# A change to a kernel

A Trainium2 kernel in Tile. Each change is traced through the code before it is run; then its result is given, and at the end why.

## The reference

~~~python
import numpy as np
import jax
import jax.numpy as jnp
def _softmax(x, axis=-1):
    return jax.nn.softmax(x, axis=axis)
def _gelu(x):
    return jax.nn.gelu(x, approximate=True)
def _silu(x):
    return jax.nn.silu(x)
def _sigmoid(x):
    return jax.nn.sigmoid(x)
def _layernorm(x, axis=-1, eps=1e-5):
    m = jnp.mean(x, axis=axis, keepdims=True)
    v = jnp.var(x, axis=axis, keepdims=True)
    return (x - m) / jnp.sqrt(v + eps)
def _scatter_add(tgt, idx, src, axis=0):
    return tgt.at[idx].add(src)
def _segment_sum(src, seg, n):
    return jax.ops.segment_sum(src, seg, n)
kernel_name = 'mk_rec_standalone_d1_rec_572006'
def setup_inputs(seed: int = 0):
    np.random.seed(seed)
    _w = jnp.asarray
    def _rec_inputs():
        import jax
        import jax.numpy as jnp
        _rk = jax.random.key(seed)
        r_x = -0.000520686 + 1.00062 * jax.random.normal(jax.random.fold_in(_rk, 1), (1024, 512), jnp.float32)
        return r_x
    r_x = _rec_inputs()
    def _L0_rec_setup():
        import jax, jax.numpy as jnp
        import numpy as np
        FEATURE_SIZE = 512
        MODEL_SIZE = 512
        EMBEDDING_SIZE = 64
        BATCH = 4096
        key = jax.random.key(seed)
        k_x, k_w, k_lw, k_lb = jax.random.split(key, 4)
        x = jax.random.normal(k_x, (BATCH, FEATURE_SIZE), dtype=jnp.float32)
        weight = jax.random.uniform(k_w, (EMBEDDING_SIZE, FEATURE_SIZE, MODEL_SIZE), dtype=jnp.float32)
        bound = 1.0 / np.sqrt(FEATURE_SIZE)
        lin_w = jax.random.uniform(k_lw, (MODEL_SIZE, FEATURE_SIZE), dtype=jnp.float32, minval=-bound, maxval=bound)
        lin_b = jax.random.uniform(k_lb, (MODEL_SIZE,), dtype=jnp.float32, minval=-bound, maxval=bound)
        return {'x': x, 'weight': weight, 'lin_w': lin_w, 'lin_b': lin_b}
    _L0_rec_all = _L0_rec_setup()
    _L0_rec_in = {k: v for k, v in _L0_rec_all.items() if k in ('weight', 'lin_w', 'lin_b', )}
    del _L0_rec_all
    return {
        "r_x": r_x,
        "L0_rec_weight": _L0_rec_in["weight"],
        "L0_rec_lin_w": _L0_rec_in["lin_w"],
        "L0_rec_lin_b": _L0_rec_in["lin_b"],
    }
def reference(r_x, L0_rec_weight, L0_rec_lin_w, L0_rec_lin_b):
    import jax
    import jax.numpy as jnp
    def _L0_rec_ref(x, weight, lin_w, lin_b):
        import jax, jax.numpy as jnp
        import numpy as np
        FEATURE_SIZE = 512
        MODEL_SIZE = 512
        EMBEDDING_SIZE = 64
        BATCH = 4096
        out_lin = x @ lin_w.T + lin_b
        xv = jnp.einsum('bf,efm->bem', x, weight)
        zp = jnp.einsum('bf,efm->bem', jnp.square(x), jnp.square(weight))
        interaction = 0.5 * jnp.sum(jnp.square(xv) - zp, axis=1)
        return out_lin + interaction
    y = _L0_rec_ref(r_x, L0_rec_weight, L0_rec_lin_w, L0_rec_lin_b)
    return y
~~~

## The kernel

This version passes the check below.

~~~python
from contextlib import ExitStack
import concourse.bass as bass
import concourse.tile as tile
from concourse import mybir
from concourse.bass import ts
from concourse._compat import with_exitstack
F32 = mybir.dt.float32
AF = mybir.ActivationFunctionType
ALU = mybir.AluOpType
class Stream:
    def __init__(self):
        self.items = []
    def at(self, t, fn):
        self.items.append((t, len(self.items), fn))
    def run(self):
        for _, _, fn in sorted(self.items, key=lambda v: v[:2]):
            fn()
@with_exitstack
def kernel_body(
    ctx: ExitStack,
    tc: tile.TileContext,
    x: bass.AP,
    weight: bass.AP,
    lin_wT: bass.AP,
    lin_b: bass.AP,
    out: bass.AP,
):
    nc = tc.nc
    _, _, _, Q = x.shape
    E, F, M = weight.shape
    P = 128
    NK = F // P
    HM = M // 2
    BK = 2 * HM
    const = ctx.enter_context(tc.tile_pool(name="const", bufs=1))
    wpool = ctx.enter_context(tc.tile_pool(name="wpool", bufs=4))
    topool = ctx.enter_context(tc.tile_pool(name="topool", bufs=3))
    tipool = ctx.enter_context(tc.tile_pool(name="tipool", bufs=3))
    w2pool = ctx.enter_context(tc.tile_pool(name="w2pool", bufs=2))
    spool = ctx.enter_context(tc.tile_pool(name="spool", bufs=3))
    zpool = ctx.enter_context(tc.tile_pool(name="zpool", bufs=6))
    psum = ctx.enter_context(
        tc.tile_pool(name="psum", bufs=3, space=bass.MemoryType.PSUM)
    )
    SLOT = {"1": 0, "2": 1, "4": 2, "5": 3, "6": 4, "7": 5, "3": 6}
    xs = const.tile([P, 7, 7, Q], F32, tag="xs", name="xs")
    w2_sum = const.tile([P, NK, M], F32, tag="w2_sum", name="w2_sum")
    acc = [
        const.tile([P, 4, BK], F32, tag=f"acc{r}", name=f"acc{r}") for r in range(2)
    ]
    def xsl(i, o):
        return xs[:, SLOT[i], SLOT[o], :]
    st = Stream()
    raw_sb = zpool.tile([P, 7, Q], F32, tag="z", name="raw_sb")
    a21_sb = w2pool.tile([P, 4, Q], F32, tag="w2", name="a21_sb")
    lw_sb = wpool.tile([P, NK, M], F32, tag="w", name="lw_sb")
    lw_src = lin_wT.rearrange("(p k) m -> p k m", k=NK)
    BLOCK = {"1": (0, 0), "2": (0, 1), "4": (1, 1)}
    a21 = {i: raw_sb[:, n, :] for n, i in enumerate("124")}
    a21 |= {i: a21_sb[:, n, :] for n, i in enumerate("5673")}
    A21 = raw_sb[:, 3:7, :]
    def load_x(r, kk, *parts):
        src = x[:, 2 * r + kk]
        for w in parts:
            if (r, kk) == (1, 0):
                nc.sync.dma_start(A21[:, w], src[:, w])
                continue
            (i,) = (i for i, rk in BLOCK.items() if rk == (r, kk))
            dst = a21[i] if w == 3 else xs[:, SLOT[i], w]
            nc.sync.dma_start(dst, src[:, w])
    load_x(0, 0, 0, 3, slice(1, 3))
    load_x(0, 1, slice(0, 3), 3)
    load_x(1, 0, slice(0, 4))
    load_x(1, 1, slice(0, 3), 3)
    for k in (slice(0, 1), slice(1, 2), slice(2, 4)):
        nc.scalar.dma_start(lw_sb[:, k], lw_src[:, k])
    def quarter(r, kk, n):
        w = slice(0, 3) if n is None else n
        for i, rk in BLOCK.items():
            if rk == (r, kk):
                return a21[i] if n == 3 else xs[:, SLOT[i], w, :]
        return A21[:, w, :]
    def outer_x(i):
        if i in BLOCK:
            return []
        def put(n):
            w = slice(0, 3) if n is None else n
            def of(o):
                return a21[o] if n == 3 else xs[:, SLOT[o], w, :]
            def src(r, kk):
                return quarter(r, kk, n)
            if i == "5":
                nc.vector.tensor_add(of(i), src(1, 0), src(1, 1))
            elif i == "6":
                nc.vector.tensor_sub(of(i), of("5"), src(0, 0))
            elif i == "7":
                nc.vector.tensor_sub(of(i), src(0, 0), src(1, 0))
            else:
                nc.vector.tensor_sub(of(i), src(0, 1), of("6"))
        return [lambda: put(None), lambda: put(3)]
    def inner_x(i):
        add, sub = nc.vector.tensor_add, nc.vector.tensor_sub
        return [
            lambda: add(xsl(i, "5"), a21[i], xsl(i, "4")),
            lambda: sub(xsl(i, "6"), xsl(i, "5"), xsl(i, "1")),
            lambda: sub(xsl(i, "7"), xsl(i, "1"), a21[i]),
            lambda: sub(xsl(i, "3"), xsl(i, "2"), xsl(i, "6")),
        ]
    A21_SUMS = zpool.tile([P, 4, Q], F32, tag="z", name="A21_sums")
    LT = [tipool.tile([P, 4, HM], F32, tag="ti", name=f"lt{kk}") for kk in range(2)]
    LIN = {}
    def spin():
        one = nc.const_aps.tensor(1.0, [P, BK], mybir.dt.bfloat16)
        zero = nc.const_aps.tensor(0.0, [P, BK], F32)
        for n in range(3):
            ps = psum.tile([P, BK], F32, tag="y", name=f"y_spin{n}", bufs=3)
            nc.tensor.matmul(ps, one[:, 0:P], one, start=True, stop=True)
        for _ in range(2):
            nc.tensor.matmul(ps, zero[:, 0:P], zero, start=True, stop=True)
    def lin(kk):
        order = [(s, j, l) for s in range(2) for j in range(2) for l in range(2)]
        if kk == 0:
            order.sort(key=lambda o: o[2])
        for s, j, l in order:
            n = 2 * s + j
            if kk == 0 and l == 0:
                tag = "xxvv"[n]
                LIN[n] = psum.tile(
                    [P, M], F32, tag=tag, name=f"lin{n}", bufs=2 if tag == "x" else 3
                )
            nc.tensor.matmul(
                LIN[n],
                quarter(0, kk, (0, 1, 3, 2)[2 * s + l])[:, ts(j, P)],
                lw_sb[:, 2 * kk + l, :],
                start=(kk == 0 and l == 0),
                stop=(kk == 1 and l == 1),
            )
    def lin_out(n):
        s, j = n // 2, n % 2
        nc.scalar.activation(
            acc[0][:, 2 * s : 2 * s + 2, ts(j, HM)],
            LIN[n].rearrange("p (u c) -> p u c", u=2),
            AF.Copy,
            scale=2.0,
        )
    def lin_x(kk, o):
        if kk == 1:
            return xsl("4", o)
        return A21[:, SLOT[o]] if o in "124" else A21_SUMS[:, "5673".index(o)]
    def a21_sums():
        add, sub = nc.vector.tensor_add, nc.vector.tensor_sub
        def of(o):
            return lin_x(0, o)
        return [
            lambda: add(of("5"), A21[:, 3], of("4")),
            lambda: sub(of("6"), of("5"), of("1")),
            lambda: sub(of("7"), of("1"), A21[:, 3]),
            lambda: sub(of("3"), of("2"), of("6")),
        ]
    def lin_p(o, bank, first):
        def fn():
            if o == "1":
                for n in "xvy":
                    LIN[n] = psum.tile(
                        [P, BK], F32, tag=n, name=f"{n}_lin", bufs=2 if n == "x" else 3
                    )
                for n in ("s5", "s2"):
                    LIN[n] = spool.tile([P, BK], F32, tag=n, name=f"{n}_lin")
            for kk in range(2):
                for j in range(2):
                    nc.tensor.matmul(
                        LIN[bank][:, ts(j, HM)],
                        lin_x(kk, o)[:, ts(j, P)],
                        operand_b(lw_sb[:, ts(kk, 2)], LT[kk], o),
                        start=(first and kk == 0 and j == 0),
                        stop=True,
                        skip_group_check=True,
                    )
        return fn
    def twice(bank, dst):
        def fn():
            o = LIN[dst] if dst in ("s5", "s2") else acc[1][:, dst]
            nc.scalar.activation(o, LIN[bank], AF.Copy, scale=2.0)
        return fn
    def lin_join(bank, s, blk):
        def fn():
            nc.vector.scalar_tensor_tensor(
                acc[1][:, blk], LIN[bank], 2.0, LIN[s], ALU.mult, ALU.add
            )
        return fn
    st.at(-40, spin)
    for kk in range(2):
        st.at(-30 + 8 * kk, lambda kk=kk: lin(kk))
        st.at(-30 + kk, lambda kk=kk: sums_t(LT[kk], lw_sb[:, ts(kk, 2)]))
    for n in range(4):
        st.at(-20 + 2 * n, lambda n=n: lin_out(n))
    for t, fn in (
        (-14, lin_p("1", "x", True)),
        (-13.5, lambda: nc.scalar.copy(LIN["y"], LIN["x"])),
        (-12, lin_p("5", "v", True)),
        (-11.5, twice("v", "s5")),
        (-10, lin_p("6", "y", False)),
        (-9.5, twice("y", "s2")),
        (-8, lin_p("2", "x", False)),
        (-7.5, twice("x", 0)),
        (-6, lin_p("7", "y", False)),
        (-5.5, lin_join("y", "s5", 3)),
        (-4, lin_p("3", "v", False)),
        (-3.5, lin_join("v", "s2", 1)),
        (-2, lin_p("4", "y", False)),
        (-1.5, twice("y", 2)),
    ):
        st.at(t, fn)
    W = {}
    def load_w(q):
        for v in range(2):
            W[q, v] = wpool.tile([P, NK, M], F32, tag="w", name=f"w{q}_{v}")
        src = [weight[2 * q + v].rearrange("(p k) m -> p k m", k=NK) for v in range(2)]
        if q == 0:
            for kk, queue in enumerate((nc.scalar, nc.sync)):
                for v in range(2):
                    queue.dma_start(W[q, v][:, ts(kk, 2)], src[v][:, ts(kk, 2)])
        else:
            for v in range(2):
                nc.sync.dma_start(W[q, v], src[v])
    def w_block(q, kk, v):
        return W[q, v][:, 2 * kk : 2 * kk + 2, :]
    TO = {}
    def outer_t(q, i):
        B11, B12 = w_block(q, 0, 0), w_block(q, 0, 1)
        B21, B22 = w_block(q, 1, 0), w_block(q, 1, 1)
        t = topool.tile([P, 2, M], F32, tag="to", name=f"to{q}_{i}")
        TO[q, i] = t
        a, b = {
            "5": lambda: (B12, B11),
            "6": lambda: (B22, TO[q, "5"]),
            "7": lambda: (B22, B12),
            "4": lambda: (B21, TO[q, "6"]),
        }[i]()
        nc.gpsimd.tensor_sub(t, a, b)
    def outer_b(q, i):
        if i in "123":
            return w_block(q, *{"1": (0, 0), "2": (1, 0), "3": (1, 1)}[i])
        return TO[q, i]
    TI = {}
    def sums_t(t, b):
        nc.gpsimd.tensor_sub(
            t[:, 0:2, :],
            b[:, :, HM:M],
            b.rearrange("p l m -> p (l m)")[:, 0:M].rearrange(
                "p (u c) -> p u c", u=2
            ),
        )
        nc.gpsimd.tensor_sub(t[:, 2, :], b[:, 1, HM:M], t[:, 0, :])
        nc.gpsimd.tensor_sub(t[:, 3, :], b[:, 1, 0:HM], t[:, 2, :])
    def inner_t(q, i):
        TI[q, i] = tipool.tile([P, 4, HM], F32, tag="ti", name=f"ti{q}_{i}")
        sums_t(TI[q, i], outer_b(q, i))
    def operand_b(b, t, o):
        return {
            "1": lambda: b[:, 0, 0:HM],
            "2": lambda: b[:, 1, 0:HM],
            "3": lambda: b[:, 1, HM:M],
            "5": lambda: t[:, 0, :],
            "7": lambda: t[:, 1, :],
            "6": lambda: t[:, 2, :],
            "4": lambda: t[:, 3, :],
        }[o]()
    def product(ps, q, i, o, start):
        rhs = operand_b(outer_b(q, i), TI[q, i], o)
        for j in range(2):
            nc.tensor.matmul(
                ps[:, ts(j, HM)],
                xsl(i, o)[:, ts(j, P)],
                rhs,
                start=(start and j == 0),
                stop=True,
                skip_group_check=True,
            )
    Z = {}
    def block_product(t0, q, i, sums):
        (addend, name), *more = sums
        d = {}
        def p(o, bank, start):
            def fn():
                product(d[bank], q, i, o, start)
            return fn
        def p1():
            for n in "xvy":
                d[n] = psum.tile(
                    [P, BK], F32, tag=n, name=f"{n}{q}_{i}", bufs=2 if n == "x" else 3
                )
            for n in ("s5", "s2"):
                d[n] = spool.tile([P, BK], F32, tag=n, name=f"{n}_{q}_{i}")
            for n in (name, *(m[1] for m in more)):
                if (q, n) not in Z:
                    Z[q, n] = zpool.tile([P, 4, BK], F32, tag="z", name=f"z{q}_{n}")
            p("1", "x", True)()
        def out_of(bank, dst, blk):
            def fn():
                if addend is None and dst is not None:
                    nc.scalar.copy(d[dst], d[bank])
                elif addend is None and not more:
                    nc.scalar.copy(Z[q, name][:, blk], d[bank])
                elif addend is not None:
                    o = Z[q, name][:, blk] if dst is None else d[dst]
                    nc.vector.tensor_add(o, d[bank], Z[q, addend][:, blk])
                for a, n, _ in more if dst is None else ():
                    nc.vector.tensor_add(Z[q, n][:, blk], d[bank], Z[q, a][:, blk])
            return fn
        def rest(engine, blk):
            def fn():
                for _, n, by in more:
                    z = [Z[q, m][:, blk] for m in (n, name, by)]
                    engine.tensor_add(*z)
            return fn
        def join(bank, s, blk):
            def fn():
                nc.vector.tensor_add(Z[q, name][:, blk], d[bank], d[s])
            return fn
        st.at(t0 + 0, p1)
        st.at(t0 + 0.5, lambda: nc.scalar.copy(d["y"], d["x"]))
        st.at(t0 + 2, p("5", "v", True))
        st.at(t0 + 2.5, out_of("v", "s5", 3))
        st.at(t0 + 4, p("6", "y", False))
        st.at(t0 + 4.5, out_of("y", "s2", 1))
        st.at(t0 + 6, p("2", "x", False))
        st.at(t0 + 6.5, out_of("x", None, 0))
        st.at(t0 + 8, p("7", "y", False))
        st.at(t0 + 8.5, join("y", "s5", 3))
        st.at(t0 + 10, p("3", "v", False))
        st.at(t0 + 10.5, join("v", "s2", 1))
        st.at(t0 + 12, p("4", "y", False))
        st.at(t0 + 12.5, out_of("y", None, 2))
        if i == "5":
            st.at(t0 + 9.6, rest(nc.vector, 3))
            st.at(t0 + 11.6, rest(nc.vector, 1))
        elif more:
            st.at(t0 + 11.6, rest(nc.gpsimd, slice(1, 4, 2)))
    def squares(t, q, name, r, wait=5):
        def sq():
            z = Z[q, name]
            for h in range(2):
                o = z[:, ts(h, 2)]
                nc.scalar.activation(o, o, AF.Square)
        st.at(t, sq)
        st.at(
            t + wait,
            lambda: nc.gpsimd.dma_start(acc[r], Z[q, name], accum_op=ALU.add),
        )
    def w_squares(t, q, v):
        first = q == 0 and v == 0
        def sq():
            w2 = w2_sum
            if not first:
                w2 = w2pool.tile([P, NK, M], F32, tag="w2", name=f"w2_{q}_{v}")
                Z[q, "w2", v] = w2
            for h in range(2):
                nc.scalar.activation(
                    w2[:, ts(h, 2)], W[q, v][:, ts(h, 2)], AF.Square
                )
        st.at(t, sq)
        if not first:
            st.at(
                t + 5,
                lambda: nc.gpsimd.dma_start(w2_sum, Z[q, "w2", v], accum_op=ALU.add),
            )
    ORDER = "1265734"
    SUMS = {
        "1": [(None, "z1")],
        "2": [("z1", "c11")],
        "6": [("z1", "z2")],
        "5": [(None, "z5"), ("z2", "z4", "z2")],
        "7": [("z2", "z3"), ("z4", "z5", "z5")],
        "3": [("z4", "c12")],
        "4": [("z3", "c21")],
    }
    NQ = E // 2
    for q in range(NQ):
        g0 = 49 * q
        st.at(-100 if q == 0 else g0 - 48.8, lambda q=q: load_w(q))
        for n, i in enumerate(ORDER):
            t0 = g0 + 7 * n
            lead = t0 - 7.5
            if i == "6":
                st.at(lead - 8, lambda q=q: outer_t(q, "5"))
                st.at(lead - 4, lambda q=q: outer_t(q, "6"))
            if i == "7":
                st.at(lead - 4, lambda q=q: outer_t(q, "7"))
            if i == "4":
                st.at(lead - 1, lambda q=q: outer_t(q, "4"))
            st.at(lead, lambda q=q, i=i: inner_t(q, i))
            block_product(t0, q, i, SUMS[i])
            if i == "2":
                squares(t0 + 14.6, q, "c11", 0)
            if i == "7":
                squares(t0 + 14.6, q, "z5", 1)
            if i == "3":
                squares(t0 + 14.6, q, "c12", 0, 5 if q < NQ - 1 else 4)
            if i == "4":
                if q < NQ - 1:
                    squares(t0 + 14.6, q, "c21", 1)
                else:
                    squares(t0 + 12.65, q, "c21", 1, 1)
        for v in range(2):
            w_squares(g0 + 14.6 + 14 * v, q, v)
    for sums, t in (
        (inner_x("1"), -29),
        (inner_x("2"), -22),
        (a21_sums(), -20),
        (inner_x("4"), -18),
        *((outer_x(m) + inner_x(m), t) for m, t in zip("5673", (-16, -5, -3, -1))),
    ):
        for n, fn in enumerate(sums):
            st.at(t + 0.1 * n, fn)
    g = 49 * NQ
    h = g - 49
    XQ, SX, TW = [], {}, {}
    bias = const.tile([P, M], F32, tag="bias", name="bias")
    def load_xq():
        for r in range(2):
            XQ.append(wpool.tile([P, 2, 4, Q], F32, tag="w", name=f"xq{r}"))
            nc.sync.dma_start(XQ[r], x[:, ts(r, 2)])
        nc.sync.dma_start(bias, lin_b.partition_broadcast(P))
    def square_xq(r, kk):
        nc.scalar.activation(XQ[r][:, kk], XQ[r][:, kk], AF.Square)
    def last_x(i):
        if i in BLOCK:
            r, kk = BLOCK[i]
            return XQ[r][:, kk]
        return SX[i]
    def last_sx(i):
        if i in "57":
            SX["tile" + i] = w2pool.tile([P, 2, 4, Q], F32, tag="w2", name=f"sx{i}")
        SX[i] = SX["tile5" if i in "56" else "tile7"][:, "5673".index(i) % 2]
        a21, a22 = XQ[1][:, 0], XQ[1][:, 1]
        if i == "5":
            nc.gpsimd.tensor_add(SX[i], a21, a22)
        elif i == "6":
            nc.gpsimd.tensor_sub(SX[i], SX["5"], last_x("1"))
        elif i == "7":
            nc.gpsimd.tensor_sub(SX[i], last_x("1"), a21)
        else:
            nc.gpsimd.tensor_sub(SX[i], last_x("2"), SX["6"])
    def last_b(kk, u):
        return w2_sum[:, ts(kk, 2), ts(u, HM)]
    def last_tw(i):
        if i in "57":
            TW["tile" + i] = topool.tile([P, 2, 2, HM], F32, tag="to", name=f"tw{i}")
        TW[i] = TW["tile5" if i in "56" else "tile7"][:, "5674".index(i) % 2]
        a, b = {
            "5": lambda: (last_b(0, 1), last_b(0, 0)),
            "6": lambda: (last_b(1, 1), TW["5"]),
            "7": lambda: (last_b(1, 1), last_b(0, 1)),
            "4": lambda: (last_b(1, 0), TW["6"]),
        }[i]()
        nc.gpsimd.tensor_sub(TW[i], a, b)
    def last_w(i):
        if i in "123":
            return last_b(*{"1": (0, 0), "2": (1, 0), "3": (1, 1)}[i])
        return TW[i]
    def last_product(ps, i, s, start):
        for j in range(2):
            for l in range(2):
                nc.tensor.matmul(
                    ps[:, ts(j, HM)],
                    last_x(i)[:, (0, 1, 3, 2)[2 * s + l], ts(j, P)],
                    last_w(i)[:, l, :],
                    start=(start and j == 0 and l == 0),
                    stop=True,
                    skip_group_check=True,
                )
    out_dst = out.rearrange("(r s j p) (u c) -> r s p u j c", r=2, s=2, j=2, u=2)
    L = {}
    def last_banks(s):
        for n in "xvy":
            L[n, s] = psum.tile(
                [P, BK], F32, tag=n, name=f"{n}_last{s}", bufs=2 if n == "x" else 3
            )
        L["o", s] = zpool.tile([P, 2, 2, BK], F32, tag="z", name=f"o_last{s}")
        L["t", s] = zpool.tile([P, 2, 2, BK], F32, tag="z", name=f"t_last{s}")
    def blk(n, s, b):
        return L[n, s][:, b // 2, b % 2]
    def last_p(i, bank, s, start):
        return lambda: last_product(L[bank, s], i, s, start)
    def last_t(s, r):
        for u in range(2):
            nc.vector.scalar_tensor_tensor(
                L["t", s][:, r, u].rearrange("p (j c) -> p j c", j=2),
                acc[r][:, 2 * s + u].rearrange("p (j c) -> p j c", j=2),
                0.5,
                bias[:, ts(u, HM)].unsqueeze(1).broadcast_to([P, 2, HM]),
                ALU.mult,
                ALU.add,
            )
    def scaled(bank, s, b):
        return lambda: nc.scalar.activation(
            blk("o", s, b), L[bank, s], AF.Copy, scale=-0.5
        )
    def minus_half(bank, s, b, addend):
        def fn():
            a = blk(addend, s, b)
            nc.vector.scalar_tensor_tensor(
                blk("o", s, b), L[bank, s], -0.5, a, ALU.mult, ALU.add
            )
        return fn
    def store(s, b):
        r, u = b // 2, b % 2
        nc.sync.dma_start(
            out_dst[r, s, :, u], blk("o", s, b).rearrange("p (j c) -> p j c", j=2)
        )
    def add_t(s, b):
        nc.vector.tensor_add(blk("o", s, b), blk("o", s, b), blk("t", s, b))
    st.at(g - 48.8, load_xq)
    for t, r, kk in ((30.6, 1, 0), (30.7, 1, 1), (35.6, 0, 0), (35.7, 0, 1)):
        st.at(h + t, lambda r=r, kk=kk: square_xq(r, kk))
    for i, t in zip("5673", (37, 40, 41, 54.7)):
        st.at(h + t, lambda i=i: last_sx(i))
    for i, t in zip("5674", (47.7, 47.8, 54.8, 54.9)):
        st.at(h + t, lambda i=i: last_tw(i))
    for s, ks in ((0, (0, 3.2, 5.2, 6, 7, 8, 9)), (1, (10, 12, 14, 16, 18, 20, 22))):
        k1, k5, k6, k2, k7, k3, k4 = (g + k for k in ks)
        st.at(k1 - 0.1, lambda s=s: last_banks(s))
        st.at(k1, last_p("1", "x", s, True))
        st.at(k1 + 0.5, lambda s=s: nc.scalar.copy(L["y", s], L["x", s]))
        st.at(k5, last_p("5", "v", s, True))
        st.at(k5 + 0.5, scaled("v", s, 3))
        st.at(k6, last_p("6", "y", s, False))
        st.at(k6 + 0.5, scaled("y", s, 1))
        st.at(k2, last_p("2", "x", s, False))
        st.at(k7, last_p("7", "y", s, False))
        st.at(k7 + 0.5, minus_half("y", s, 3, "o"))
        st.at(k3, last_p("3", "v", s, False))
        st.at(k3 + 0.5, minus_half("v", s, 1, "o"))
        st.at(k4, last_p("4", "y", s, False))
        if s == 0:
            st.at(k2 + 0.5, scaled("x", s, 0))
            st.at(k4 + 0.5, scaled("y", s, 2))
        else:
            st.at(k2 + 0.5, minus_half("x", s, 0, "t"))
            st.at(k4 + 0.5, minus_half("y", s, 2, "t"))
            for b, k in ((0, k2), (3, k7), (1, k3), (2, k4)):
                st.at(k + 0.6, lambda b=b: store(1, b))
    for r, t in ((0, 11), (1, 13)):
        st.at(g + t, lambda r=r: last_t(0, r))
        st.at(g + t + 0.1, lambda r=r: last_t(1, r))
        for u in range(2):
            st.at(g + t + 0.2, lambda b=2 * r + u: add_t(0, b))
            st.at(g + t + 0.2, lambda b=2 * r + u: store(0, b))
    for b in (3, 1):
        st.at(g + 15, lambda b=b: add_t(1, b))
    with tc.manual_schedule():
        st.run()
def kernel(r_x, L0_rec_weight, L0_rec_lin_w, L0_rec_lin_b):
    import numpy as np
    import concourse.bacc as bacc
    from concourse.bass_utils import run_bass_kernel_spmd
    B, F = np.shape(r_x)
    xb = np.asarray(r_x).reshape(2, 2, B // 4, F // 4, 2, 2)
    xb = xb.transpose(3, 0, 4, 1, 5, 2).reshape(F // 4, 4, 4, B // 4)
    xb = xb[:, :, [0, 1, 3, 2]]
    arrays = {
        "x": np.ascontiguousarray(xb),
        "weight": np.ascontiguousarray(L0_rec_weight),
        "lin_wT": np.ascontiguousarray(np.asarray(L0_rec_lin_w).T),
        "lin_b": np.ascontiguousarray(L0_rec_lin_b),
    }
    nc = bacc.Bacc("TRN2", target_bir_lowering=False, num_devices=1)
    args = [
        nc.dram_tensor(n, a.shape, F32, kind="ExternalInput").ap()
        for n, a in arrays.items()
    ]
    shape = (B, arrays["lin_wT"].shape[1])
    args.append(nc.dram_tensor("out", shape, F32, kind="ExternalOutput").ap())
    with tile.TileContext(nc) as tc:
        kernel_body(tc, *args)
    r = run_bass_kernel_spmd(nc, [arrays], core_ids=[0])
    return r.results[0]["out"]
~~~

## The check

Each version is built for the chip and then run in the instruction-level simulator with its race detector on. The run must end, and the outputs must be finite and agree with the reference within bounds. A version can fail by a data race, a semaphore race, a deadlock, NaN or inf, wrong values, a read of memory that it has not written, or a refusal by the build. The simulator fills memory that was never written with NaN and refuses most reads of bytes that still belong to an earlier tile. Tile gives a tile its slot at its first write; tiles of one tag take their slots in the order in which the code first writes them, while other ready work may be reordered; a deadlock over slots is found when the kernel is built.

## Change 1, to the kernel above

~~~diff
--- before.py
+++ after.py
@@ -80,7 +80,7 @@
             if rk == (r, kk):
                 return a21[i] if n == 3 else xs[:, SLOT[i], w, :]
         return A21[:, w, :]
-    def outer_x(i):
+    def outer_x(i, eng=nc.vector):
         if i in BLOCK:
             return []
         def put(n):
@@ -90,16 +90,16 @@
             def src(r, kk):
                 return quarter(r, kk, n)
             if i == "5":
-                nc.vector.tensor_add(of(i), src(1, 0), src(1, 1))
+                eng.tensor_add(of(i), src(1, 0), src(1, 1))
             elif i == "6":
-                nc.vector.tensor_sub(of(i), of("5"), src(0, 0))
+                eng.tensor_sub(of(i), of("5"), src(0, 0))
             elif i == "7":
-                nc.vector.tensor_sub(of(i), src(0, 0), src(1, 0))
+                eng.tensor_sub(of(i), src(0, 0), src(1, 0))
             else:
-                nc.vector.tensor_sub(of(i), src(0, 1), of("6"))
+                eng.tensor_sub(of(i), src(0, 1), of("6"))
         return [lambda: put(None), lambda: put(3)]
-    def inner_x(i):
-        add, sub = nc.vector.tensor_add, nc.vector.tensor_sub
+    def inner_x(i, eng=nc.vector):
+        add, sub = eng.tensor_add, eng.tensor_sub
         return [
             lambda: add(xsl(i, "5"), a21[i], xsl(i, "4")),
             lambda: sub(xsl(i, "6"), xsl(i, "5"), xsl(i, "1")),
@@ -107,7 +107,8 @@
             lambda: sub(xsl(i, "3"), xsl(i, "2"), xsl(i, "6")),
         ]
     A21_SUMS = zpool.tile([P, 4, Q], F32, tag="z", name="A21_sums")
-    LT = [tipool.tile([P, 4, HM], F32, tag="ti", name=f"lt{kk}") for kk in range(2)]
+    lt_sb = zpool.tile([P, 2, 4, HM], F32, tag="z", name="lt_sb")
+    LT = [lt_sb[:, kk] for kk in range(2)]
     LIN = {}
     def spin():
         one = nc.const_aps.tensor(1.0, [P, BK], mybir.dt.bfloat16)
@@ -115,8 +116,10 @@
         for n in range(3):
             ps = psum.tile([P, BK], F32, tag="y", name=f"y_spin{n}", bufs=3)
             nc.tensor.matmul(ps, one[:, 0:P], one, start=True, stop=True)
-        for _ in range(2):
-            nc.tensor.matmul(ps, zero[:, 0:P], zero, start=True, stop=True)
+        for n in (BK, HM):
+            nc.tensor.matmul(
+                ps[:, 0:n], zero[:, 0:P], zero[:, 0:n], start=True, stop=True
+            )
     def lin(kk):
         order = [(s, j, l) for s in range(2) for j in range(2) for l in range(2)]
         if kk == 0:
@@ -343,7 +346,14 @@
             for h in range(2):
                 o = z[:, ts(h, 2)]
                 nc.scalar.activation(o, o, AF.Square)
+        def add(h):
+            z = Z[q, name][:, ts(h, 2)]
+            nc.vector.tensor_add(acc[r][:, ts(h, 2)], acc[r][:, ts(h, 2)], z)
         st.at(t, sq)
+        if wait is None:
+            for h in range(2):
+                st.at(t + 3, lambda h=h: add(h))
+            return
         st.at(
             t + wait,
             lambda: nc.gpsimd.dma_start(acc[r], Z[q, name], accum_op=ALU.add),
@@ -401,7 +411,7 @@
                 if q < NQ - 1:
                     squares(t0 + 14.6, q, "c21", 1)
                 else:
-                    squares(t0 + 12.65, q, "c21", 1, 1)
+                    squares(t0 + 12.65, q, "c21", 1, None)
         for v in range(2):
             w_squares(g0 + 14.6 + 14 * v, q, v)
     for sums, t in (
@@ -409,10 +419,12 @@
         (inner_x("2"), -22),
         (a21_sums(), -20),
         (inner_x("4"), -18),
-        *((outer_x(m) + inner_x(m), t) for m, t in zip("5673", (-16, -5, -3, -1))),
+        *((outer_x(m) + inner_x(m), t) for m, t in zip("567", (-16, -5, -3))),
     ):
         for n, fn in enumerate(sums):
             st.at(t + 0.1 * n, fn)
+    for n, fn in enumerate(outer_x("3", nc.gpsimd) + inner_x("3", nc.gpsimd)):
+        st.at(14 + n, fn)
     g = 49 * NQ
     h = g - 49
     XQ, SX, TW = [], {}, {}
@@ -541,14 +553,13 @@
             st.at(k4 + 0.5, minus_half("y", s, 2, "t"))
             for b, k in ((0, k2), (3, k7), (1, k3), (2, k4)):
                 st.at(k + 0.6, lambda b=b: store(1, b))
-    for r, t in ((0, 11), (1, 13)):
-        st.at(g + t, lambda r=r: last_t(0, r))
-        st.at(g + t + 0.1, lambda r=r: last_t(1, r))
-        for u in range(2):
-            st.at(g + t + 0.2, lambda b=2 * r + u: add_t(0, b))
-            st.at(g + t + 0.2, lambda b=2 * r + u: store(0, b))
+    for t, q, r in ((11, 0, 0), (11.1, 1, 0), (13, 1, 1), (18.7, 0, 1)):
+        st.at(g + t, lambda q=q, r=r: last_t(q, r))
+    for t, b in ((11.2, 0), (11.2, 1), (18.8, 2), (18.8, 3)):
+        st.at(g + t, lambda b=b: add_t(0, b))
+        st.at(g + t, lambda b=b: store(0, b))
     for b in (3, 1):
-        st.at(g + 15, lambda b=b: add_t(1, b))
+        st.at(g + 13.1, lambda b=b: add_t(1, b))
     with tc.manual_schedule():
         st.run()
 def kernel(r_x, L0_rec_weight, L0_rec_lin_w, L0_rec_lin_b):
~~~

### Trace

1. The diff, hunk by hunk.
 - `outer_x` and `inner_x` gain an `eng` parameter, default `nc.vector`. They touch xs, raw_sb and a21_sb.
 - `LT` becomes two views of `lt_sb`, [P,2,4,HM], pool zpool tag "z". It leaves tipool tag "ti".
 - `spin`: the two fp32 matmuls write `ps[:, 0:n]` for n = 512 and 256, PSUM tag "y".
 - `squares` gets a path for `wait is None`: two vector adds into acc[r] at t+3, and no accumulating DMA.
 - The last c21 takes that path.
 - The x sums of "3" move from -1 to 14..19, on gpsimd.
 - `last_t`, `add_t(0,·)` and `store(0,·)` get new times: 11, 11.1, 13, 18.7, and 11.2, 18.8.
 - `add_t(1, b)` for b = 3, 1 moves from g+15 to g+13.1.

2. Engine parameter. `nc = tc.nc` is bound before both defs, so the default resolves. The "3" ops on gpsimd are fp32 add and sub on SBUF only (xs, raw_sb, a21_sb), and no PSUM operand enters. The Trainium skill page on PSUM bars gpsimd from PSUM alone. The operands are legal.

3. Are the "3" sums in time? With ORDER "1265734", "3" has n=5, so t0=35 for q=0 and its first product is at 35. The six ops sit at 14, 15 (outer) and 16, 17, 18, 19 (inner). The outer ops' sources are xs slot "2" columns 0:3, raw_sb[:,1], xs slot "6" and a21["6"], where "6" was computed from -5. `sub(xsl(i, "3"), xsl(i, "2"), xsl(i, "6"))` at 19 follows op 17, which writes inner "6". No reader of outer slot "3" comes before 35. The producers precede the readers, and the cross-engine waits are generated by Tile.

4. Do the longer lives block a slot? a21_sb (tag "w2", 2 bufs) is last read at 18. The first w2 square tile, w2_0_1, is written at 14.6+14=28.6, and it has the second slot anyway. raw_sb (tag "z") is last read at 15. The z first writes run raw_sb, lt_sb (-30), A21_sums (-20), z0_z1 (6.5), c11 (13.5), z2 (20.5): six tiles in six bufs. The seventh, z4 at 27.5, needs a release. lt_sb ends at -2, A21_sums ends with the -2 block at the latest, and raw_sb ends at 15. Every release stands earlier in the stream than the need, so no cycle forms.

5. lt_sb size: 2·4·256·4 = 8192 bytes, equal to a [P,4,512] fp32 z tile, so the slot does not grow. `LT[kk]` is a view, and `t[:, 0:2, :]` in `sums_t` indexes it as A21 is indexed elsewhere. Both halves are written at -30 and -29. The first matmul read through it is `lin_p("5")` at -12, after all four slices. The count of tag "ti" falls, which closes this one.

6. `spin`: 512 and 256 columns of fp32 fit one 2 KiB bank, lhsT is 128 columns, and both matmuls have start=True. Nobody reads ps. The "y" banks are later opened by a copy into LIN["y"] over all 512 columns, after the release. Could the cleared or set bits hurt? `lin_p("6","y",False)` adds onto copied values and needs set bits. Any matmul write sets bits on its columns, while first_mm clears the whole bank on the quadrants the matmul writes, here all four: the Trainium skill (PSUM page) says the zero region is the 2 KiB bank × those quadrants. So the last spin matmul leaves bits 0..255 set and 256..511 clear in the third y bank.

7. Does y_lin land in that bank? The y tiles are y_spin0, 1, 2, then y_lin, y0_1, y0_2. With three bufs, rotation gives y_lin bank 0, y0_1 bank 1, y0_2 bank 2, the bank of y_spin2. Block "2" copies x into y, then `product(d["y"], ..., "6", start False)` writes j=0 at columns 0..255 with set bits, so it adds. For j=1 at columns 256..511 the bits are clear, so it overwrites and the copied "1" product is lost there. That would be finite and wrong. The slot choice is the allocator's: it is certain only that some y tile first uses that bank, and each y tile of this kernel up to the last is seeded by a copy and then accumulated with start=False. So whichever tile takes it loses columns 256..511 of its seed. The simulator follows the written bits, so this counts as a real fault.

8. The last c21: blocks are complete at t0+6.5, 8.5, 10.5, 12.5, the Square is at t0+12.65, and the adds are at t0+15.65 = g+8.65. The earlier accumulation into acc[1] (z5) is issued at g-1.4. acc[1] is read by `last_t` at g+13 and g+18.7. All operands are SBUF fp32 and the order holds.

9. Tail, s=0: the o blocks are final at 6.5 (b0), 7.5 (b3), 8.5 (b1), 9.5 (b2). `last_t(0,0)` at 11 precedes the adds of b 0, 1 at 11.2, and `last_t(0,1)` at 18.7 precedes b 2, 3 at 18.8. Each add is inserted before its store at the same time. This half is sound.

10. Tail, s=1: k1..k4 = 10, 12, 14, 16, 18, 20, 22 in the order k1, k5, k6, k2, k7, k3, k4. `scaled("v", s, 3)` writes o block 3 at 12.5. `scaled("y", s, 1)` writes o block 1 at k6+0.5 = 14.5. `add_t(1, b)` now runs at 13.1 for both. For b=3 the block was written at 12.5, and t[1,1] was written at 13. For b=1 the call reads `blk("o", 1, 1)`, whose first write is at 14.5. Under the old time 15 it came after.

11. Does anything else write o_last1[:, 0, 1] earlier? Apart from `add_t(1, b)` itself, the s=1 writers are the scaled calls (blocks 3, 1) and `minus_half` at 16.5, 18.5, 20.5, 22.5. None is before 13.1. The tile has its slot from 12.5, and that slot of tag "z" carries bytes of an earlier z tile at block 1. The stream is sorted by time, so the read is traced ahead of the write on every schedule. Tile can only make the later write wait for it.

12. Weighing. The read at g+13.1 touches bytes never written under o_last1, which the simulator refuses. It is certain. Step 7's loss of seed changes only finite values, which a comparison at the end would show, and the refused read stops the run before any comparison. The forecast is a failure by a read of bytes belonging to an earlier tile.

Verdict before the run: it reads memory that it has not written, or goes out of bounds (chance of passing: 3 in 100).

### Result

The version read memory that it had not written, or went out of bounds.

~~~text
RuntimeError: Attempt to read data for sbuf tensor o_last1_8445 (id: 1209) accessed memory that's potentially conflicting with
  - z31_z3_8276 (line 300, id: 1193)
~~~

## Trying a fix

Steps 10 and 11 found it: `add_t(1, 1)` at g+13.1 reads the unwritten block 1 of o_last1 (id 1209), whose slot still holds z31_z3 (id 1193). That add must follow 14.5. Step 7's cleared bits are mended too: the full-width spin matmul now comes last.

~~~diff
--- before.py
+++ after.py
@@ -117,5 +117,5 @@
             ps = psum.tile([P, BK], F32, tag="y", name=f"y_spin{n}", bufs=3)
             nc.tensor.matmul(ps, one[:, 0:P], one, start=True, stop=True)
-        for n in (BK, HM):
+        for n in (HM, BK):
             nc.tensor.matmul(
                 ps[:, 0:n], zero[:, 0:P], zero[:, 0:n], start=True, stop=True
@@ -559,6 +559,6 @@
         st.at(g + t, lambda b=b: add_t(0, b))
         st.at(g + t, lambda b=b: store(0, b))
-    for b in (3, 1):
-        st.at(g + 13.1, lambda b=b: add_t(1, b))
+    for t, b in ((13.1, 3), (14.6, 1)):
+        st.at(g + t, lambda b=b: add_t(1, b))
     with tc.manual_schedule():
         st.run()
~~~

At 14.6 block 1 holds `scaled("y", 1, 1)` from 14.5 and its addend from 11.1; `minus_half` reads the sum at 20.5. Block 3 keeps 13.1, after 12.5 and 13. The 512-column spin matmul, now last, leaves every bit of its bank set, so the seeded y tile accumulates. Tile counts and space stay the same. The remaining risk is a wrong value that the refused read hid, for instance in the moved "3" sums; their order looks sound. Chance of passing: 92 in 100.

The patched version passed the check.

The pass confirms the move of the b=1 add to 14.6, which cures the refused read while block 3 keeps 13.1; the times only sort the stream, and no other item falls between 14.6 and g+15, so the b=1 add is back at its place from before change 1. The argument for the spin swap is the rule on the written bits. The patched version was not run on a chip.

## Why change 1 failed

The rule on reading an earlier tile's bytes comes from the check's text: for most reads, this add's among them, a block has to be written under its own tile before it is read, and a write to a sibling block does not count. Before the change, g+15 put both `add_t(1, b)` calls after both `scaled` writes.

A chip would be harmed too, by the code alone (not run): the early add stores a sum of stale bytes, then `scaled` overwrites block 1, so its `t` term, half of acc plus bias, is missing from the output.

The trace in hindsight. The forecast was right; steps 10 and 11 decided it, and the times they quote recount correctly. Step 11's "None is before 13.1" is false of the writers it lists, since block 3 is written at 12.5; it holds for block 1, which is what the argument needs. Step 3's "No reader of outer slot "3" comes before 35" is false too: the four inner ops at 16 to 19 read that slot. Each follows the writes that it reads, so the order of the sums still holds. Step 7 guesses a rotation ("rotation gives y_lin bank 0") and then rightly leaves the slot to the allocator. By the Trainium skill's PSUM page, the 256-column matmul, when last, does leave columns 256..511 clear. Which y tile meets them, and how large the error is against the bounds, no printed run shows: the failing run stopped at the read, and the patched version reorders the two matmuls. So step 12's "which a comparison at the end would show" is unproven. The pass settles for the simulator the doubts over gpsimd operands, the z and w2 slots and the c21 adds; it leaves the chip open.

To carry over. When a read of one block of a tile, such as an in-place update, is moved earlier in a time-sorted stream, compare its new time with the write of that same block whose value it needs, since its sibling blocks may be written at other times.
